# A change to a kernel

A Trainium2 kernel in raw Bass. Each change is traced through the code before it is run; then its result is given, and at the end why.

## The inputs

The reference program's inputs, by name, type and shape:

~~~text
x: float32 [2, 512, 128]
cond_256: float32 [2, 32]
L0_cond_rms_w: float32 [128]
L0_cond_wg_W: float32 [128, 8]
L0_cond_wg_b: float32 [8]
L0_cond_gg_W: float32 [32, 8]
L0_cond_gg_b: float32 [8]
L0_cond_W1: float32 [8, 128, 256]
L0_cond_b1: float32 [8, 256]
L0_cond_W2: float32 [8, 256, 256]
L0_cond_b2: float32 [8, 256]
L0_cond_W3: float32 [8, 256, 128]
L0_cond_b3: float32 [8, 128]
L0_ffn_q_w: float32 [128, 128]
L0_ffn_q_b: float32 [128]
L0_ffn_k_w: float32 [128, 64]
L0_ffn_k_b: float32 [64]
L0_ffn_v_w: float32 [128, 64]
L0_ffn_v_b: float32 [64]
L0_ffn_o_w: float32 [128, 128]
L0_ffn_o_b: float32 [128]
L0_ffn_router_w: float32 [128, 8]
L0_ffn_router_b: float32 [8]
L0_ffn_w1: float32 [8, 128, 256]
L0_ffn_b1: float32 [8, 256]
L0_ffn_w2: float32 [8, 256, 128]
L0_ffn_b2: float32 [8, 128]
L1_cond_Wqkv: float32 [384, 128]
L1_cond_bqkv: float32 [384]
L1_cond_Wout: float32 [128, 128]
L1_cond_bout: float32 [128]
L1_cond_Wc1: float32 [128, 160]
L1_cond_bc1: float32 [128]
L1_cond_Wc2: float32 [16, 128]
L1_cond_bc2: float32 [16]
L1_cond_We1: float32 [128, 32]
L1_cond_be1: float32 [128]
L1_cond_We2: float32 [128, 128]
L1_cond_be2: float32 [128]
L1_cond_ln_g: float32 [128]
L1_cond_ln_b: float32 [128]
L1_ffn_router_w: float32 [16, 128]
L1_ffn_router_b: float32 [16]
L1_ffn_w1: float32 [16, 128, 512]
L1_ffn_b1: float32 [16, 512]
L1_ffn_w2: float32 [16, 512, 128]
L1_ffn_b2: float32 [16, 128]
~~~

## The kernel

This version passes the check below. Parts that the changes do not touch are left out, as marked.

~~~python
import concourse.bass as bass
from concourse import mybir
from contextlib import ExitStack
P = 128
B, S, D = 2, 512, 128
TPB = S // P
NT = B * TPB
EA, MA = 8, 256
EB, MB = 8, 256
EC, MC = 16, 512
CAP = 160
WA = 4 * MA + 4
GA = ((1, 4), (4, 8))
NTA = tuple(2 * (b - a) + EA - 1 for a, b in GA)
S0 = EA + 3
S1 = S0 + NTA[0]
NIA = S1 + NTA[1]
RING, YRING = 6, 4
NSLOT = EC * CAP
NST = NSLOT // P
ROW = D + 1
NPAIR = 2 * B * S
H = 16
HPG = 4
NG = H // HPG
SL = 32
VW = 16
HD = (4, 8)
FC = MC // P
CD = 32
FI = 0.3 * 0.7
ON_CHIP = tuple((L, G) for L in range(2) for G in (0, 1, 2, 4))
NSEL = 3
WB = 4 * MB // 2 + 2
# ... lines 35 to 41 stand in the diff
         ("steps", TPB), ("lower", EA * EA), ("tile_at", EC), ("before", P)]
LATE = [("wqk0", P), ("bqk0", 1), ("wv0", H * HD[0]), ("bv0", H * HD[0]), ("wo0", P), ("bo0", 1),
        ("rb_w", EB), ("rb_b", EB), ("b2b", P),
        ("wq1", P), ("wk1", P), ("wv1", P), ("bq1", 1), ("bk1", 1), ("bv1", P),
        ("wc1x", P), ("wc1c", P), ("bc1", 1), ("wc2", H), ("bc2", H),
        ("we1", P), ("be1", 1), ("we2", P), ("be2", P), ("ln_g", P), ("ln_b", P), ("pe", S),
        ("wout", P), ("bout_col", 1), ("bout", P), ("rc_w", EC), ("rc_b", EC),
        ("b1c", EC * FC), ("b2c", EC), ("ones", P), ("minus", 1), ("pair", 2 * NT)]
def places(fields):
    at, out = 0, {}
    for name, n in fields:
        out[name] = (at, at + n)
        at += n
    return out, at
EARLY_AT, EARLY_N = places(EARLY)
LATE_AT, LATE_N = places(LATE)
def build(nc, x_tok_d, xT_d, early_d, late_d, sel_d, wa_d, wb_d, wc_d, out_d):
    F32, F32R, BF16, U32 = mybir.dt.float32, mybir.dt.float32r, mybir.dt.bfloat16, mybir.dt.uint32
    ALU, ACT, AX = mybir.AluOpType, mybir.ActivationFunctionType, mybir.AxisListType
    ctx = ExitStack()
    with ctx:
        def sb(name, shape, dt=F32):
            return ctx.enter_context(nc.sbuf_tensor(name, shape, dt))
        def sem(name):
            return ctx.enter_context(nc.semaphore(name))
        packed_d = nc.dram_tensor("packed_rows", [NSLOT, ROW], F32, kind="Internal").ap()
        x_put_d = [nc.dram_tensor(f"x_pairs{g}", [NTB * P, D], F32, kind="Internal").ap() for g in range(2)]
        x_put_d = [x_put_d[g] for g in (0, 1, 1, 0)]
        y_put_d = [nc.dram_tensor(f"y_pairs{g}", [NTG[g] * P, D], F32, kind="Internal").ap() for g in range(4)]
        pair_d = nc.dram_tensor("result_pairs", [NPAIR, D], F32, kind="Internal").ap()
        parts_d = [[[nc.dram_tensor(f"{kind}_parts{L}{b}", [H, 3, HD[L], S], F32, kind="Internal").ap() for kind in "qk"]
                    for b in range(B)] for L in range(2)]
        REGIONS = (("xT_yT", 2 * B * S), ("wa", EA * WA), ("wb", EB * WB), ("wc_late", EC // 2 * 2 * MC),
                   ("work", 4608))
        with ExitStack() as once:
            f32_at = {name: once.enter_context(nc.sbuf_tensor(name, [P, n], F32)) for name, n in REGIONS}
        f32r_at = {name: sb(name + "_r", [P, n], F32R) for name, n in REGIONS}
        x_tok = sb("x_tok", [P, NT, D])
        xT_yT = f32_at["xT_yT"][:, :].rearrange("p (k s) -> p k s", k=2)
        xT, yT = xT_yT[:, 0, :], xT_yT[:, 1, :]
        mlaT = xT
        early = sb("early", [P, EARLY_N])
        late = sb("late", [P, LATE_N])
        sel0 = sb("sel0", [P, NSEL, 4, P], F32R)
        sel1 = f32r_at["wc_late"][:, 4096:4096 + NSEL * 4 * P].rearrange("p (n w s) -> p n w s", n=NSEL, w=4)
        sel = (sel0[:, :, :, :], sel1)
        wa = f32_at["wa"][:, :].rearrange("p (e n) -> p e n", e=EA)
        wb = f32_at["wb"][:, :].rearrange("p (e n) -> p e n", e=EB)
        wc_late = f32_at["wc_late"][:, :].rearrange("p (e n) -> p e n", e=EC // 2)
        wc = [wa[:, e, 0:2 * MC] if e < EC // 2 else wc_late[:, e - EC // 2, :] for e in range(EC)]
        ident_r = sb("ident_r", [P, P], F32R)
        wgs = sb("wgs", [P, EA])
        gbias = sb("gbias", [P, B, EA])
        ssq = sb("ssq", [P, NT])
        rstd = sb("rstd", [P, NT])
        lg = sb("lg", [P, NT, EC])
        pr = sb("pr", [P, NT, EC])
        rmx = sb("rmx", [P, NT])
        rsm = sb("rsm", [P, NT])
        top8 = sb("top8", [P, NT, 8])
        idx8 = sb("idx8", [P, NT, 8], U32)
        idxf = sb("idxf", [P, NT, 2])
        oh = sb("oh", [P, 2, NT, EC])
        cw = sb("cw", [P, NT, EA])
        c0 = sb("c0", [P, NT, D])
        work = f32_at["work"]
        to_pack = work[:, 0:2 * NT * ROW].rearrange("p (k t c) -> p k t c", k=2, t=NT)
        y = to_pack[:, 0, :, 0:D]
        squares = work[:, 0:NT * D].rearrange("p (t d) -> p t d", d=D)
        cwT = work[0:EA, 4096:4608]
        OT, aoT, tT = work[:, 3072:3584], work[:, 3584:4096], work[:, 4096:4608]
        h1_a = work[:, 1024:1792].rearrange("p (i c s) -> p i c s", i=3, c=2)
        y_a = work[:, 1792:2304].rearrange("p (i d) -> p i d", i=YRING)
        h2_a = work[:, 2304:3072].rearrange("p (i c s) -> p i c s", i=3, c=2)
        xpT = work[:, 3072:4096].rearrange("p (i s) -> p i s", i=8)
        y_dense = yT.rearrange("p (e d) -> p e d", d=D)
        back_a = [work[:, 0:6 * D].rearrange("p (t k d) -> p t k d", k=2, d=D),
                  yT.rearrange("p (t k d) -> p t k d", k=2, d=D)]
        wa_ring = f32_at["wc_late"][:, 0:RING * WA].rearrange("p (r n) -> p r n", r=RING)
        wa_space = f32_at["wa"][:, :]
# ... lines 122 to 134 left out
        NV = B * TPB * H * VW
        v_c = sb("v_c", [P, NV + S])
        vaug = v_c[:, 0:NV].rearrange("p (b t h v) -> p b t h v", b=B, t=TPB, h=H)
        cT = v_c[:, NV:NV + S]
        Kp = sb("Kp", [P, 3, HPG, S], F32R)
        Ks = sb("Ks", [P, 2, S])
        over = cT[:, 0:32].rearrange("p (e t) -> p e t", e=EA)
        tiles_of, first_at = cT[:, 32:40], cT[:, 40:48]
        below = cT[:, 64:128].rearrange("p (e f) -> p e f", e=EA)
        rank = cT[:, 128:160].rearrange("p (t e) -> p t e", t=TPB)
        picked = cT[:, 160:224].rearrange("p (k t e) -> p k t e", k=2, t=TPB)
        ends, expert_f = cT[0:1, 224:232], cT[0:1, 232:248]
        past = cT[0:1, 256:384].rearrange("p (i e) -> p i e", e=EA)
# ... lines 148 to 167 left out
        coh = sb("coh", [P, TPB, H])
# ... lines 169 to 191 left out
        SLOTS = {"p2": (2, 3), "p3": (3, 4), "p4": (4, 5), "p5": (5, 6),
                 "m0": (0, 1), "m1": (1, 2), "s0": (2, 4), "s1": (4, 6), "pv": (6, 7), "mi": (7, 8)}
        full = {s: sem("full_" + s) for s in SLOTS}
        taken = {s: sem("taken_" + s) for s in SLOTS}
        def ps(s):
            a, b = SLOTS[s]
            return PS[:, a, :] if b == a + 1 else PS[:, a:b, :]
        x_in, xT_in, early_in, late_in, sel_in = (sem(n) for n in ("x_in", "xT_in", "early_in", "late_in", "sel_in"))
        sel1_in = sem("sel1_in")
        wa_in = [sem(f"wa_in{e}") for e in range(EA)]
        wb_in = sem("wb_in")
        wc_in = [sem(f"wc_in{q}") for q in range(4)]
        consts_r, consts_b = sem("ident_r_ready"), sem("bf16_consts")
        zero_ready, pool_clear, clear0 = sem("zero_ready"), sem("pool_clear"), sem("cleared")
        ssq_done, var_done, sd_done = sem("ssq_done"), sem("var_done"), sem("sd_done")
        gate_w_ready = sem("gate_w_ready")
        shifted, expd, cw_ready = sem("logits_shifted"), sem("logits_expd"), sem("cw_ready")
        dve_chain = sem("dve_chain")
        oha_ready, put_a_ready, ring_set = sem("oha_ready"), sem("put_a_ready"), sem("ring_set")
        x_put, y_got = ([sem(f"{n}{g}") for g in range(4)] for n in ("x_rows_put", "y_rows_got"))
        xp_in = [[sem(f"xp_in{g}_{q}") for q in range(TPB)] for g in range(4)]
        y_out = [sem(f"y_rows_out{r}") for r in range(YRING)]
        c0_ready, keys_clear, keys_set = sem("c0_ready"), sem("keys_clear"), sem("keys_set")
        x_clear = [sem(f"x_rows_clear{g}") for g in range(2)]
        c1_ready = sem("c1_ready")
        field_rT, field_var, field_sd, field_fp = sem("field_rT"), sem("field_var"), sem("field_sd"), sem("field_fp")
        field_mx, field_exp = sem("field_mx"), sem("field_exp")
        H_done, MP_ready, pv_read = sem("high_parts"), sem("maxima_placed"), sem("exps_used")
        parts_out, Kp_set = sem("parts_out"), sem("Kp_set")
        queries_in, keys_in = [sem(f"queries_in{i}") for i in range(3)], [sem(f"keys_in{i}") for i in range(2)]
        coh_e, x_cond_set = sem("coh_expd"), sem("x_plus_cond")
        ohb_ready = sem("ohb_ready")
        gdiff, gexp = sem("gate_difference"), sem("gate_exp")
        put_ready, back_ready, pack_ready = sem("put_ready"), sem("back_ready"), sem("rows_to_pack")
        ZEROED = 16 * (NST // 4 + NPAIR // P // 4)
        zeroed, putted, pk_in = sem("packed_zeroed"), sem("rows_put"), [sem(f"packed_in{q}") for q in range(NST // 4)]
        eo_out, got_in = sem("results_out"), [sem(f"results_in{c}") for c in range(NT // 2)]
        out_ready, out_done = sem("out_ready"), sem("out_done")
        def ea(name):
            a, b = EARLY_AT[name]
            return early[:, a:b]
        def la(name):
            a, b = LATE_AT[name]
            return late[:, a:b]
        ident = ea("ident")
        filled_at = {}
        def wait_full(eng, key):
            s, n = filled_at[key]
            eng.wait_ge(full[s], n)
            return ps(s)
        def wait_taken(eng, key):
            s, n = filled_at[key]
            eng.wait_ge(taken[s], n)
        NGB = B * NG
        STEPS = NGB * TPB
        def maxima_at(i, place):
            n = 3 if i in (TPB - 1, TPB) else 2
            first = 2 * (i + TPB + 1) + (0 if i < TPB else 1 if i == TPB else 2)
            return [divmod(h, 2) for h in (range(first, first + 1) if place == 0 else range(first + 1, first + n))]
        PARTS_OUT, STACK_IN = 16 * 6, 16 * HPG
        LOADED = [(L, G) for L in range(2) for G in range(NGB) if (L, G) not in ON_CHIP]
        PLACED = sorted(LOADED + [(0, 4), (1, 1), (1, 2), (1, 4)])
        def queries_at(L, G):
            return STACK_IN * sum(1 for at in LOADED[:LOADED.index((L, G)) + 1] if at[1] % 3 == G % 3)
        def jobs(L, i, place):
            G, kt = divmod(i, TPB)
            if place == 0:
                return ({1: [("stackQ", 2)], 4: [("sum_a", 1, 0)], 8: [("stackQ", 4)]},
                        {4: [("sum_b", 1, 0)], 9: [("stackQ", 4)]})[L].get(i, []) + {2: [("turn", G - 1)] * (G > 0),
                                                                  3: [("maxT", G + 1)] * (G + 1 < NGB)}.get(kt, [])
            out = ({4: [("sum_a", 1, 1)], 5: [("cT", 1)], 6: [("qk", 1, 0)], 7: [("stackK", 4)], 9: [("v", 1)]},
                   {1: [("vsum", 0)], 4: [("sum_b", 1, 1)], 5: [("cT", 1)], 6: [("qk", 1, 0)], 7: [("qk", 1, 1)],
                    8: [("stackK", 4)], 10: [("tanh", 1)], 11: [("coh", 1)], 13: [("v", 1)], 14: [("vsum", 1)]})[L].get(i, [])
            mid = NG * TPB
            out += ({mid + 3: [("aoT", 0)], mid + 4: [("proj", 0)], mid + 5: [("mrow", 0), ("logits", 0)],
                     mid + 7: [("count_a", 2)], mid + 9: [("gates_b", 0)], mid + 12: [("weightsT", 0), ("ring", 0), ("ring", 1)],
                     mid + 13: [("bias", 0), ("ring", 2), ("ring", 3)], mid + 14: [("ring", 4), ("ring", 5)]},
                    {mid + 5: [("aoT", 0)], mid + 6: [("proj", 0)], mid + 9: [("y", 0)],
                     STEPS - 6: [("logits", 0)], STEPS - 4: [("count", 0)]})[L].get(i, [])
            return out
# ... lines 272 to 286 stand in the diff
        def item_b(n):
            return n if 0 <= n < NTB else n - GAP_B if NTB + GAP_B <= n < 2 * NTB + GAP_B else None
        a_jobs = {(1, 0): [("count_a", 0)], (3, 2): [("count_a", 1)], (5, 2): [("gates_a",)],
                  (S0 - 2, 1): [("xp", 0, 0)], (S0 + 1, 1): [("xp", 0, 1)], (S0 + 5, 1): [("xp", 0, 2)],
                  (S0 + 9, 1): [("xp", 0, 3)], (S1 - 3, 0): [("xp", 1, 0)], (S1 + 1, 1): [("xp", 1, 1)],
                  (S1 + 5, 1): [("xp", 1, 2)], (S1 + 9, 1): [("xp", 1, 3)],
                  (12, 2): [("weightsT_a", 0)], (13, 2): [("bias_a", 0)], (14, 2): [("weightsT_a", 1)],
                  (15, 2): [("bias_a", 1)], (13, 0): [("field", 0)], (15, 0): [("field", 1)], (17, 0): [("field_sd",)],
                  (18, 0): [("field_fp",)], (20, 0): [("field", 2)], (22, 0): [("field", 3)], (22, 2): [("field_exp",)],
                  (24, 0): [("field_norm",)],
                  **{(16 + k, 2): [("dense_a", 2 * k), ("dense_a", 2 * k + 1)] for k in range(EA // 2)},
                  (34, 0): [("sum_a", 0, None)], (34, 2): [("cT", 0)], (35, 2): [("qk", 0, 0), ("v", 0)],
                  (36, 2): [("stackK", 0), ("stackQ", 0), ("stackK2", 0)],
                  (37, 2): [("max", 0, 0), ("max", 0, 1), ("stackK", 1), ("stackK2", 1)],
                  (38, 2): [("max", 1, 0), ("max", 1, 1), ("stackQ", 1)],
                  (39, 2): [("max", 2, 0), ("max", 2, 1), ("stackK", 2), ("stackK2", 2)],
                  (40, 2): [("max", 3, 0), ("max", 3, 1), ("place", 0), ("max", TPB, 0), ("maxT", 0), ("max", TPB, 1)]}
        WARM_A = {(38, "max"): 1, (39, "max"): 3, (40, "max"): 3, (40, "maxT"): 3}
        A_ONLY = ("count_a", "gates_a", "xp", "weightsT_a", "bias_a", "field", "field_sd", "field_fp", "field_exp",
                  "field_norm", "dense_a", "sum_a")
        def live(n):
            return 0 <= n < EA or S0 <= n < NIA
        def h2_by_vector(n):
            return S0 <= n < NIA - 4
        def item_a(n):
            if n < EA:
                return None, n
            return (0, n - S0) if n < S1 else (1, n - S1)
        def xp_at(g, i):
            return 4 * ((TPB * g + i // 4) % 2) + i % 4
        def weights_of(n):
            return wa[:, n, :] if n < EA else wa_ring[:, (n - S0) % RING, :]
        NQ = NST // 4
        ROWS, EO_ROWS = 4 * P, 2 * P
        c_steps, pks, eos = [], 0, 0
        for e in range(-1, EC):
            while pks * ROWS < min(e + 3, EC) * CAP and (pks * ROWS < (e + 2) * CAP or e >= 0):
                c_steps.append(("pk", pks))
                pks += 1
            if e + 1 < EC:
                c_steps.append(("h1", e + 1))
            while (eos + 1) * EO_ROWS <= e * CAP:
                c_steps.append(("eo", eos))
                eos += 1
            if e >= 0:
                c_steps.append(("out", e))
        c_steps += [("eo", k) for k in range(eos, 2 * NQ)]
        block = ctx.enter_context(nc.Block())
        @block.tensor
        def _(pe):
            fills = {s: 0 for s in SLOTS}
            mm = nc.tensor.matmul
            def claim(key, s):
                if fills[s]:
                    pe.wait_ge(taken[s], fills[s])
                fills[s] += 1
                filled_at[key] = (s, fills[s])
                return ps(s)
            def filled(last, key):
                last.then_inc(full[filled_at[key][0]], 1)
            in_turn = {"on": False, "n": 0}
            def spot(usual):
                if not in_turn["on"]:
                    return usual
                in_turn["n"] += 1
                return ("m0", "m1", "mi")[in_turn["n"] % 3]
            def transposes(key, s, tiles, n=P, k=P):
                p = claim(key, s)
                for i, t in enumerate(tiles):
                    last = nc.tensor.transpose(p[0:n, i * P:i * P + k] if k == P else p[0:n, i * k:(i + 1) * k],
                                               t, ident[0:k, 0:k])
                filled(last, key)
            def warm(n, s):
                for _ in range(n):
                    mm(ps(s), ident_r[:, :], Kp[:, 0, 0, :], start=True, stop=True)
            def keep_warm(n):
                pe.wait_ge(taken["m0"], fills["m0"])
                for _ in range(n):
                    mm(ps("m0"), Qs[:, 0, 0:P], Kp[:, 0, 0, :], start=True, stop=True)
            def field(step):
# ... lines 367 to 383 left out
            def attention(L):
                hd = HD[L]
                src = c0 if L == 0 else x1
                def cT_(b):
                    pe.wait_ge((c0_ready, c1_ready)[L], b + 1)
                    transposes((L, "cT", b), spot("mi"), [src[:, b * TPB + t, :] for t in range(TPB)])
                def qk(b, i):
                    wait_taken(pe, (L, "cT", b))
                    w = la("wqk0") if L == 0 else la(("wq1", "wk1")[i])
                    filled(mm(claim((L, "qk", b, i), spot("mi")), w, cT, start=True, stop=True), (L, "qk", b, i))
                def v(b):
                    wait_taken(pe, (L, "cT", b))
                    p = claim((L, "v", b), spot("mi"))
                    for t in range(TPB):
                        last = mm(p[:, t * P:t * P + H * hd], cT[:, t * P:(t + 1) * P], la("wv0" if L == 0 else "wv1"),
                                  start=True, stop=True)
                    filled(last, (L, "v", b))
                def tanh(b):
                    filled(mm(claim(("tanh", b), spot("mi")), la("wc1x"), cT, start=True, stop=True), ("tanh", b))
                def coh_(b):
                    wait_taken(pe, ("tanh", b))
                    p = claim(("coh", b), spot("mi"))
                    for t in range(TPB):
                        last = mm(p[:, t * H:(t + 1) * H], tT[:, t * P:(t + 1) * P], la("wc2"), start=True, stop=True)
                    filled(last, ("coh", b))
# ... lines 409 to 414 left out
                def stack(G, i):
                    if (G, i) == (0, 0):
                        pe.wait_ge((sel_in, sel1_in)[L], 16)
                    wait_taken(pe, (L, "qk", G // NG, L))
# ... lines 419 to 524 left out
                def job(name, *at):
                    if name in ("stackK", "stackQ"):
                        stack(at[0], ("stackK", "stackQ").index(name))
                    elif name == "max":
                        maxima(*at)
                    elif name not in ("stackK2", "place", "sum_a", "sum_b", "gates_b", "ring"):
                        {"y": y_, "logits": logits, "count": count, "weightsT": lambda b: weightsT("b", b),
                         "bias": lambda b: bias("b", b, la("b2b")), "cT": cT_, "qk": qk, "v": v, "tanh": tanh,
                         "coh": coh_, "vsum": vsum_, "turn": turn, "mrow": mrow, "count_a": count_a, "xp": xp,
                         "maxT": place_maxima, "aoT": aoT_, "proj": proj}[name](*at)
# ... lines 535 to 569 left out
            def a_h1(n):
# ... lines 571 to 574 left out
                else:
                    pe.wait_ge(ring_set, n - S0 + 1)
                    wait_taken(pe, ("xp", g, i // 4))
# ... lines 578 to 605 left out
            def xp(g, q):
                pe.wait_ge(xp_in[g][q], 16)
                transposes(("xp", g, q), "mi" if g < 2 else ("m0", "m1")[q % 2],
# ... lines 609 to 625 left out
            def a_job(name, *at):
                if name in A_ONLY:
                    if name in ("count_a", "xp", "field", "weightsT_a", "bias_a"):
                        {"count_a": count_a, "xp": xp, "field": field, "weightsT_a": lambda b: weightsT("a", b),
# ... lines 630 to 649 left out
            def b_h1(m):
                g, i = 2 + m // NTB, m % NTB
                pe.wait_ge(ring_set, sum(NTA) + m + 1)
                wait_taken(pe, ("xp", g, i // 4))
# ... lines 654 to 670 left out
            xp(2, 0)
# ... lines 672 to 727 left out
        def _(act):
# ... lines 729 to 774 left out
            def xp(g, q):
                p = wait_full(act, ("xp", g, q))
                n, a = min(4 * q + 4, NTG[g]) - 4 * q, xp_at(g, 4 * q)
                to = (xpT if g < 2 else xTb)[:, a:a + n, :].rearrange("p i s -> p (i s)")
                A(to, p[:, 0:n * P], ACT.Copy).then_inc(taken[filled_at["xp", g, q][0]], 1)
            def attention(L):
                def cT_(b):
                    p = wait_full(act, (L, "cT", b))
                    A(cT, p, ACT.Copy).then_inc(taken[filled_at[(L, "cT", b)][0]], 1)
                def qk(b, i):
                    p = wait_full(act, (L, "qk", b, i))
# ... lines 786 to 789 left out
                def tanh(b):
                    p = wait_full(act, ("tanh", b))
                    A(tT, p, ACT.Tanh, bias=bc1c[:, b:b + 1]).then_inc(taken[filled_at[("tanh", b)][0]], 1)
                def coh_(b):
                    wait_taken(act, ("coh", b))
                    A(coh[:, :, :], coh2[:, b, :, :], ACT.Exp, scale=-1.0).then_inc(coh_e, 1)
                def stackK(G, half):
# ... lines 797 to 809 left out
                def stackQ(G):
# ... lines 811 to 839 left out
                def mrow(b):
                    p = wait_full(act, ("mrow", b))
                    if b:
                        act.wait_ge(x_put[2], 16 * 2 * TPB)
# ... lines 844 to 848 left out
                def job(name, *at):
                    if name in ("stackK", "stackK2"):
                        stackK(at[0], int(name == "stackK2"))
                    elif name in ("cT", "qk", "tanh", "coh", "stackQ", "maxT", "aoT", "proj", "mrow", "gates_b", "count", "xp"):
                        {"mrow": mrow, "gates_b": gates_b, "xp": xp, "count": count, "cT": cT_, "qk": qk, "tanh": tanh, "coh": coh_,
                         "stackQ": stackQ, "maxT": shifted_queries, "aoT": aoT_, "proj": proj}[name](*at)
# ... lines 855 to 870 left out
            def a_job(name, *at):
                if name not in A_ONLY:
                    first["job"](name, *at)
                elif name in ("gates_a", "xp", "field", "field_sd", "field_exp"):
                    {"gates_a": gates_a, "xp": xp, "field": field, "field_sd": field_sd_, "field_exp": field_exp_}[name](*at)
# ... lines 876 to 904 left out
            xp(2, 0)
# ... lines 906 to 935 left out
        def _(dve):
# ... lines 937 to 959 left out
            V.tensor_copy(before_b[:, :], ea("before")).then_inc(consts_b, 1)
# ... lines 961 to 1044 left out
            def sum_b(b, part):
# ... lines 1046 to 1144 left out
            def attention(L):
                hd = HD[L]
                def qk(b, i):
                    p = wait_full(dve, (L, "qk", b, i))
# ... lines 1149 to 1151 left out
                    V.scalar_tensor_tensor(lo[:, :], p, bias, hi[:, :], ALU.add, ALU.subtract).then_inc(
                        taken[filled_at[(L, "qk", b, i)][0]], 1)
# ... lines 1154 to 1162 left out
                def coh_(b):
                    p = wait_full(dve, ("coh", b))
                    V.tensor_tensor(coh2[:, b, :, :], p[:, 0:TPB * H].rearrange("p (t h) -> p t h", h=H),
                                    la("bc2").unsqueeze(1).to_broadcast([P, TPB, H]), ALU.add).then_inc(
                        taken[filled_at[("coh", b)][0]], 1)
                def vsum_(b):
# ... lines 1169 to 1172 left out
                    link(V.tensor_scalar(coh[:, :, :], coh[:, :, :], 1e-8 / (1.0 - FI), (1.0 + 1e-8) / (1.0 - FI),
                                         ALU.mult, ALU.add))
                    link(V.reciprocal(coh2[:, b, :, :], coh[:, :, :]))
# ... lines 1176 to 1183 left out
                def place(G):
# ... lines 1185 to 1258 left out
                def job(name, *at):
                    if name == "max":
                        maxima(*at)
                    elif name == "place":
                        place(*at)
                    elif name in ("logits", "count", "weightsT", "bias", "qk", "v", "coh", "vsum", "turn", "y", "sum_a", "sum_b",
                                  "count_a", "gates_b", "ring"):
                        {"sum_b": sum_b, "count_a": places_a, "gates_b": gates_b, "ring": lambda m: ring_b(m, expert_b(m)), "y": y_, "logits": logits, "count": count, "weightsT": lambda b: weightsT("b", b),
                         "bias": lambda b: bias("b", b, x1), "qk": qk, "v": v, "coh": coh_, "vsum": vsum_,
                         "sum_a": sum_a, "turn": norm}[name](*at)
                def main():
                    for i in range(STEPS):
                        G, kt = divmod(i, TPB)
                        if kt == TPB - 2 and 0 < G < NGB - 1:
                            place(G + 1)
# ... lines 1274 to 1279 left out
                        if i == TPB - 2:
                            place(1)
# ... lines 1282 to 1359 left out
        def _(sp):
# ... lines 1361 to 1373 left out
            def rows_in(g):
                sp.wait_ge(x_put[g], 16 * 2 * (GA[g][1] - GA[g][0] if g < 2 else TPB))
# ... lines 1376 to 1388 left out
            def parts(L, b):
                first = HPG * min(G % NG for l, G in LOADED if (l, G // NG) == (L, b))
                if L == 0:
                    sp.wait_ge(H_done, b + 1)
                    wait_taken(sp, (0, "qk", b, 0))
                    n = H * HD[0]
                    sources = [[t[n * i:n * (i + 1), :] for t in (qH, qL)] for i in range(2)]
                else:
                    for i in range(2):
                        sp.wait_ge(H_done, B + 2 * b + i + 1)
                        wait_taken(sp, (1, "qk", b, i))
# ... lines 1400 to 1477 left out
        @block.gpsimd
        def _(pool):
            blank = ao[:, :, :].rearrange("p t d -> p (t d)")
            nc.gpsimd.memset(blank[:, 0:D], 0.0).then_inc(zero_ready, 1)
            nc.gpsimd.memset(blank[:, D:ROW], float(2 * NPAIR)).then_inc(zero_ready, 1)
            nc.gpsimd.memset(blank[:, ROW:], 0.0).then_inc(zero_ready, 1)
            nc.gpsimd.memset(Kp[:, :, :, :].rearrange("p a j s -> p (a j s)").bitcast(F32), 0.0).then_inc(keys_clear, 1)
            nc.gpsimd.memset(Qs[:, :, :].rearrange("p a s -> p (a s)").bitcast(F32), 0.0).then_inc(keys_set, 1)
            nc.gpsimd.memset(Ks[:, :, :].rearrange("p a s -> p (a s)"), 0.0).then_inc(keys_set, 1)
            nc.gpsimd.memset(MP[:, :, :, :].rearrange("p a j s -> p (a j s)").bitcast(F32), 0.0)
            nc.gpsimd.memset(vaug[:, :, :, :, :], 0.0).then_inc(pool_clear, 1)
            pool.wait_ge(pool_clear, 1)
            nc.gpsimd.memset(vaug[:, :, :, :, HD[0]:HD[0] + 1], 1.0).then_inc(clear0, 1)
            pool.wait_ge(x_in, 16)
            for g in range(2):
                pool.wait_ge(x_clear[g], 16)
                pool.wait_ge(put_a_ready, g + 1)
                for t in range(*GA[g]):
                    for k in range(2):
                        pool.indirect_dma_start(out=x_put_d[g],
                                                out_offset=bass.IndirectOffsetOnAxis(ap=put_a[:, k, t:t + 1], axis=0),
                                                in_=x_tok[:, t, :], in_offset=None, bounds_check=NTA[g] * P - 1,
                                                oob_is_err=False).then_inc(x_put[g], 16)
            pool.dma_start(sel0[:, :, :, :].rearrange("p n w s -> p (n w s)"), sel_d[:, 0:NSEL * 4 * P]).then_inc(sel_in, 16)
            pool.wait_ge(keys_set, 2)
            pool.wait_ge(clear0, 1)
            for j in range(HPG):
                nc.gpsimd.memset(Ks[SL * j:SL * j + 2, :, :], -1.0).then_inc(keys_set, 1)
            def place_keys(L, groups):
                for G in groups:
                    n = PLACED.index((L, G))
                    if (L, G) in LOADED:
                        loads = sum(1 for at in LOADED[:LOADED.index((L, G)) + 1] if PLACED.index(at) % 2 == n % 2)
                        pool.wait_ge(keys_in[n % 2], STACK_IN * loads)
                    else:
                        wait_taken(pool, (L, "stack", G, 0))
                    if G >= 3:
                        wait_full(pool, (L, "s", TPB * (G - 3) + TPB - 1, 1))
                    elif L:
                        wait_full(pool, (0, "s", TPB * (NGB - 3 + (G - NGB) % 3) + TPB - 1, 1))
                    for j in range(HPG):
                        rows = slice(SL * j, SL * (j + 1))
                        nc.gpsimd.tensor_copy(Kp[rows, G % 3, j, :], Ks[rows, n % 2, :]).then_inc(Kp_set, 1)
                        pool.wait_ge(Kp_set, HPG * n + j + 1)
            def rows_back(g, t):
                to = back_a[g][:, t - GA[g][0], :, :] if g < 2 else back_b[g - 2][:, t % TPB, :, :]
                for k in range(2):
                    pool.indirect_dma_start(out=to[:, k, :], out_offset=None, in_=y_put_d[g],
                                            in_offset=bass.IndirectOffsetOnAxis(ap=put_a[:, k, t:t + 1], axis=0),
                                            bounds_check=NTG[g] * P - 1, oob_is_err=False).then_inc(y_got[g], 16)
            for g in range(2):
                for r in range(YRING):
                    pool.wait_ge(y_out[r], 16 * len(range(r, sum(NTA[:g + 1]), YRING)))
                if g:
                    pool.wait_ge(c0_ready, 1)
                for t in range(*GA[g]):
                    rows_back(g, t)
            pool.wait_ge(keys_set, 2 + HPG)
            for g in range(2):
                pool.wait_ge(y_got[g], 16 * 2 * (GA[g][1] - GA[g][0]))
            place_keys(0, [3])
            pool.wait_ge(c0_ready, 2)
            nc.gpsimd.tensor_tensor(x1[:, :, :], x_tok[:, :, :], c0[:, :, :], ALU.add).then_inc(x_cond_set, 1)
            pool.dma_start(sel1.rearrange("p n w s -> p (n w s)"), sel_d[:, NSEL * 4 * P:]).then_inc(sel1_in, 16)
            place_keys(0, range(4, NGB))
            def rows_out(b):
                pool.wait_ge(put_a_ready, 2 + b + 1)
                wait_taken(pool, ("mrow", b))
                for q in range(TPB):
                    pool.wait_ge(xp_in[1 - b][q], 16)
                for t in range(TPB):
                    for k in range(2):
                        pool.indirect_dma_start(out=x_put_d[2 + b],
                                                out_offset=bass.IndirectOffsetOnAxis(
                                                    ap=put_a[:, k, b * TPB + t:b * TPB + t + 1], axis=0),
                                                in_=mla_rows[:, t, :], in_offset=None, bounds_check=NTB * P - 1,
                                                oob_is_err=False).then_inc(x_put[2 + b], 16)
            def results_back(b):
                for r in range(YRING):
                    pool.wait_ge(y_out[r], 16 * len(range(r, sum(NTG[:2 + b + 1]), YRING)))
# ... lines 1558 to 1565 stand in the diff
            pool.wait_ge(y_got[3], 16 * 2 * TPB)
            nc.gpsimd.tensor_copy(to_pack[:, :, :, D], la("pair").rearrange("p (k t) -> p k t", k=2)
                                  ).then_inc(pack_ready, 1)
            pool.wait_ge(pack_ready, 1)
            place_keys(1, range(3, NGB))
            for b in range(B):
                T = slice(b * TPB, (b + 1) * TPB)
                wait_taken(pool, ("y", b))
                nc.gpsimd.tensor_copy(to_pack[:, 1, T, 0:D], y[:, T, :]).then_inc(pack_ready, 1)
                pool.wait_ge(put_ready, b + 1)
                pool.wait_ge(pack_ready, b + 2)
                for t in range(b * TPB, (b + 1) * TPB):
                    for k in range(2):
                        pool.indirect_dma_start(out=packed_d,
                                                out_offset=bass.IndirectOffsetOnAxis(ap=put_at[:, k, t:t + 1], axis=0),
                                                in_=to_pack[:, k, t, :], in_offset=None, bounds_check=NSLOT - 1,
                                                oob_is_err=False).then_inc(putted, 16)
            for q in range(2 * NQ):
                pool.wait_ge(back_ready, q // 2 + 1)
                wait_taken(pool, ("eo", q))
                for t in (2 * q, 2 * q + 1):
                    pool.indirect_dma_start(out=pair_d,
                                            out_offset=bass.IndirectOffsetOnAxis(ap=back_at[:, t:t + 1], axis=0),
                                            in_=eo_tok[:, t, :], in_offset=None, bounds_check=NPAIR - 1,
                                            oob_is_err=False).then_inc(eo_out, 16)
def kernel(**inputs):
    import numpy as np
    import concourse.bacc as bacc
    from concourse.bass_utils import run_bass_kernel_spmd
    a = {k: np.asarray(v) for k, v in inputs.items()}
    f4 = np.float32
    def rows(m):
        m = np.asarray(m, f4)
        out = np.zeros((P, m.shape[1]), f4)
        out[:m.shape[0]] = m
        return out
    def rep(v):
        return np.broadcast_to(np.asarray(v, f4).reshape(1, -1), (P, v.size))
    def cols(v):
        return np.asarray(v, f4).reshape(-1, P).T
    x = a["x"].reshape(B * S, D)
    cond = a["cond_256"]
    q_w = a["L0_ffn_q_w"].reshape(D, H, D // H)[:, :, :HD[0]].reshape(D, H * HD[0])
    q_b = a["L0_ffn_q_b"].reshape(H, D // H)[:, :HD[0]].reshape(-1)
    wqkv, bqkv = a["L1_cond_Wqkv"], a["L1_cond_bqkv"]
    wc1 = a["L1_cond_Wc1"]
    s_, e_ = np.arange(S, dtype=f4), np.arange(0, D, 2, dtype=f4)
    inv = f4(10000.0) ** np.repeat(e_ / f4(D), 2)
    early = {
        "wg": a["L0_cond_wg_W"], "rms": cols(a["L0_cond_rms_w"]), "gg": rows(a["L0_cond_gg_W"]),
        "cond_rep": rows(np.repeat(cond.T[:, :, None], P, axis=2).reshape(CD, B * P)),
        "wg_b": rep(a["L0_cond_wg_b"]), "gg_b": rep(a["L0_cond_gg_b"]),
        "steps": rep(P * np.arange(TPB, dtype=f4)), "lower": rep(P * np.tril(np.ones((EA, EA), f4), -1)),
        "tile_at": rep(P * np.arange(EC, dtype=f4)), "before": np.triu(np.ones((P, P), f4), 1),
        "b3a": rows(a["L0_cond_b3"]),
        "cond": rows(cond.T), "iota": rep(np.arange(EC, dtype=f4)), "ident": np.eye(P, dtype=f4),
    }
    minus = np.zeros((P, 1), f4)
    for j in range(HPG):
        minus[SL * j:SL * j + 2] = -1.0
    late = {
        "wqk0": np.concatenate([q_w, a["L0_ffn_k_w"]], 1), "bqk0": cols(np.concatenate([q_b, a["L0_ffn_k_b"]])),
        "wv0": a["L0_ffn_v_w"], "bv0": rep(a["L0_ffn_v_b"]), "wo0": a["L0_ffn_o_w"], "bo0": cols(a["L0_ffn_o_b"]),
        "rb_w": a["L0_ffn_router_w"], "rb_b": rep(a["L0_ffn_router_b"]),
        "b2b": rows(a["L0_ffn_b2"]),
        "wq1": wqkv[0:D].T, "wk1": wqkv[D:2 * D].T, "wv1": wqkv[2 * D:3 * D].T,
        "bq1": cols(bqkv[0:D]), "bk1": cols(bqkv[D:2 * D]), "bv1": rep(bqkv[2 * D:3 * D]),
        "wc1x": wc1[:, :D].T, "wc1c": rows(wc1[:, D:].T), "bc1": cols(a["L1_cond_bc1"]),
        "wc2": a["L1_cond_Wc2"].T, "bc2": rep(a["L1_cond_bc2"]),
        "we1": rows(a["L1_cond_We1"].T), "be1": cols(a["L1_cond_be1"]), "we2": a["L1_cond_We2"].T,
        "be2": rep(a["L1_cond_be2"]), "ln_g": rep(a["L1_cond_ln_g"]), "ln_b": rep(a["L1_cond_ln_b"]),
        "pe": np.sin(s_[:, None] / inv[None, :]).T,
        "wout": a["L1_cond_Wout"].T, "bout_col": cols(a["L1_cond_bout"]), "bout": rep(a["L1_cond_bout"]),
        "rc_w": a["L1_ffn_router_w"].T, "rc_b": rep(a["L1_ffn_router_b"]),
        "b1c": cols(a["L1_ffn_b1"]), "b2c": cols(a["L1_ffn_b2"]),
        "ones": np.ones((P, P), f4), "minus": minus,
        "pair": (2 * (np.arange(NT)[None, None, :] * P + np.arange(P)[:, None, None])
                 + np.arange(2)[None, :, None]).reshape(P, 2 * NT).astype(f4),
    }
    sel = np.zeros((P, 2 * NSEL, 4, P), f4)
    for at, (L, G) in enumerate((L, G) for L in range(2) for G in range(NSEL)):
# ... lines 1647 to 1677 left out
~~~

## The check

Each version is built for the chip and then run in the instruction-level simulator with its race detector on. The run must end, and the outputs must be finite and agree with the reference within bounds. A version can fail by a data race, a semaphore race, a deadlock, NaN or inf, wrong values, a read of memory that it has not written, or a refusal by the build. The simulator fills memory that was never written with NaN and refuses most reads of bytes that still belong to an earlier tile.

## Change 1, to the kernel above

~~~diff
--- before.py
+++ after.py
@@ -35,7 +35,7 @@
 NTB = 2 * TPB + EB - 1
 NTG = NTA + (NTB, NTB)
 RINGB = 6
-GAP_B = 2
+GAP_B = 8
 LOOPS_B = 2 * NTB + GAP_B + 2
 EARLY = [("wg", EA), ("rms", 1), ("gg", EA), ("cond_rep", B * P), ("wg_b", EA), ("gg_b", EA),
          ("b3a", P), ("cond", B), ("iota", EC), ("ident", P),
@@ -272,15 +272,15 @@
         LATE_B = {(1, 0): [("turn", NGB - 1)], (2, 1): [("aoT", B - 1)], (4, 0): [("proj", B - 1)],
                   (5, 0): [("mrow", B - 1), ("logits", B - 1)], (8, 0): [("count_a", 3)], (11, 0): [("gates_b", B - 1)],
                   (12, 0): [("weightsT", B - 1)], (13, 0): [("bias", B - 1)]}
-        XP_B = {(2, 1): [("xp", 2, 1)], (6, 1): [("xp", 2, 2)], (10, 1): [("xp", 2, 3)], (16, 2): [("xp", 3, 0)],
-                (18, 1): [("xp", 3, 1)], (22, 1): [("xp", 3, 2)], (26, 1): [("xp", 3, 3)]}
-        NEXT_B = {(24, 0): [("sum_b", 0, None)], (24, 2): [("cT", 0)], (25, 2): [("qk", 0, 0)], (26, 0): [("qk", 0, 1)],
-                  (27, 0): [("stackK", 0), ("stackK2", 0)], (27, 2): [("stackQ", 0), ("stackK", 1)],
-                  (28, 0): [("stackQ", 1), ("v", 0)], (28, 2): [("max", 0, 0), ("max", 0, 1)],
-                  (29, 0): [("stackK", 2)], (29, 2): [("max", 1, 0), ("max", 1, 1)],
-                  (30, 0): [("stackQ", 2)], (30, 2): [("max", 2, 0), ("max", 2, 1)],
-                  (32, 0): [("max", 3, 0), ("max", 3, 1), ("tanh", 0)], (32, 2): [("place", 0), ("max", TPB, 0), ("coh", 0)],
-                  (33, 2): [("maxT", 0), ("max", TPB, 1)]}
+        XP_B = {(2, 1): [("xp", 2, 1)], (6, 1): [("xp", 2, 2)], (10, 1): [("xp", 2, 3)], (22, 2): [("xp", 3, 0)],
+                (24, 1): [("xp", 3, 1)], (28, 1): [("xp", 3, 2)], (32, 1): [("xp", 3, 3)]}
+        NEXT_B = {(16, 2): [("sum_b", 0, None), ("cT", 0)], (17, 2): [("qk", 0, 0)], (18, 0): [("qk", 0, 1)],
+                  (19, 0): [("stackK", 0), ("stackK2", 0)], (19, 2): [("stackQ", 0), ("stackK", 1)],
+                  (20, 0): [("stackQ", 1), ("v", 0)], (20, 2): [("max", 0, 0), ("max", 0, 1)],
+                  (21, 0): [("stackK", 2)], (21, 2): [("max", 1, 0), ("max", 1, 1)],
+                  (22, 0): [("stackQ", 2)], (24, 2): [("max", 2, 0), ("max", 2, 1)],
+                  (26, 0): [("max", 3, 0), ("max", 3, 1)], (28, 2): [("place", 0), ("max", TPB, 0)],
+                  (30, 2): [("maxT", 0), ("max", TPB, 1)], (38, 0): [("tanh", 0)], (38, 2): [("coh", 0)]}
         def fill_jobs(n, place):
             at = (n, place)
             return [(0, k) for k in LATE_B.get(at, [])] + [(0, k) for k in XP_B.get(at, [])] + [(1, k) for k in NEXT_B.get(at, [])]
@@ -1558,8 +1558,8 @@
                 for t in range(b * TPB, (b + 1) * TPB):
                     rows_back(2 + b, t)
             rows_out(0)
+            results_back(0)
             rows_out(1)
-            results_back(0)
             place_keys(1, [1, 2])
             results_back(1)
             pool.wait_ge(zeroed, ZEROED)
~~~

### Trace

1. The diff, in order.
- `GAP_B = 8`: changes `LOOPS_B` and `item_b`, so it moves layer 0's second batch (group 3) later.
- `XP_B`: moves `("xp", 3, q)`, which touches slots m0/m1, `xTb` and `xp_in[3]`.
- `NEXT_B`: moves layer 1's start (`sum_b`, cT, qk, stacks, v, max, place, maxT) earlier and tanh/coh later. It touches `x1`, `cT`, `Ks`, `Kp`, `coh2`, `tT` and PSUM slots.
- Pool: `results_back(0)` now precedes `rows_out(1)`. This touches `y_out`, `y_got[2]`, `x_put[3]`, `x_put_d[3]` and `mla_rows`.

2. Loop numbers. `NTB` = 8 + 8 - 1 = 15. `LOOPS_B` = 30 + 8 + 2 = 40, so n runs 0..39. `item_b(n)` gives n for 0..14, None for 15..22, and n - 8 for 23..37, which is 15..29. All 30 items appear once. The two extra trips suggest that work on an item ends two loops after its h1: item 14 at n=16 and item 29 at n=39. The largest job key, (38, 2), lies inside the range, so no job is dropped.

3. Is each `xp` before its use and after the last use of its columns? `xp_at(3,0)` = 4*((12+0)%2) = 0, so `xp(3,0)` fills columns 0..3 of `xTb`, last held by items 8..11 from `xp(2,2)`. At (22,2) those h1 products are long issued, and item 15's h1 is at 23. `xp(3,1)` at (24,1) fills columns 4..7 for item 19 at n=27; the old users are items 12..14. `xp(3,2)` at (28,1) refills columns 0..3 after items 15..18 (n=23..26), before item 23 at n=31. `xp(3,3)` at (32,1) refills 4..6 after items 19..22 (n=27..30), before item 27 at n=35. The Activation copy waits `wait_full(act, ("xp", g, q))`, set by a transpose that TensorE runs after those matmuls; the Trainium skill says MATMULs complete in program order. All four are sound.

4. Does `sum_b` still have its data? At (16,2) it needs group 2's rows. Its body (from line 1046) is left out. On Pool, `results_back(0)` waits `y_out[r]` for `range(r, 45, 4)`: 12, 11, 11 and 11 completions, which cover items 0..44 and thus all of group 2. It then issues 8 gathers, each raising `y_got[2]` by 16, 128 in all. Those waits cover group 2 and need none of group 3's 15 items, so the earlier position is possible.

5. Could TensorE block before producing item 14's result? `cT_` waits `pe.wait_ge((c0_ready, c1_ready)[L], b + 1)` in place 2 of n=16. If place 2 came before item 14's last product, or if VectorE ran `sum_b` before evacuating it, the loop would close on itself. Lines 654 to 670 and the engines' loops are left out. The printed facts are that the drain ends at n=16 and the job sits in the last place named there. That is tight, but no printed line shows a cycle.

6. Pool order, `rows_out(1)`. It waits `put_a_ready` >= 4, `mrow` of batch 1 taken, and `xp_in[0][q]`. Count_a 3 is at (8,0), gates_b at (11,0), and mrow at (5,0); none needs `y_got[2]`. Activation's mrow waits `act.wait_ge(x_put[2], 16 * 2 * TPB)`, fed by `rows_out(0)`, still first on the queue. So neither call before it depends on `rows_out(1)` through these lines.

7. Does the swap close a cycle through Sync? The new edge is `y_out` of group 2, then `results_back(0)`, then `rows_out(1)`, then `x_put[3]`, then `rows_in(3)` with `sp.wait_ge(x_put[g], ...)`. If Sync performed `rows_in(3)` before it sent out group 2's last y rows, it would wait for itself. The order of those calls, lines 1400 to 1477, is left out and cannot be read here. With the y rows first, `rows_out(1)` runs after n=16 and the loads arrive before PE needs `xp(3,0)` at (22,2). This remains the largest open risk.

8. Does the earlier gather overwrite bytes that `rows_out(1)` still reads? `back_b` is declared out of sight. In the old order the gathers followed the scatters with no wait on `x_put[3]`, and the Trainium skill says that DMAs sharing a queue are not ordered. An overlap of `back_b[0]` with `mla_rows` would therefore already have been an unordered pair unless the y rows ordered it, and group 2's y rows do not depend on `x_put[3]`. The swap adds no overlap. In DRAM, `rows_out(1)` writes `x_put_d[3]`, the same tensor as `x_put_d[0]`, still guarded by `xp_in[0]`; the gather reads `y_put_d[2]`, a different tensor.

9. Is `y_out` ambiguous now that layer 1 work lies between groups? Item 45 has ring index 45 % 4 = 1, like item 41. In the new order group 3 needs `x_put[3]`, issued after Pool's `y_out` waits, so item 45's increment cannot help meet them. The wait becomes stricter.

10. Layer 1 keys. `place_keys(1, [1, 2])` waits `wait_taken(pool, (L, "stack", G, 0))`, fed by stackK 1 at (19,2) and stackK 2 at (21,0). It also waits on layer 0 scores: for G=1, 5 + (1-8)%3 = 7; for G=2, 5 + 0 = 5. Both belong to layer 0's finished steps. `PLACED` gives (1,1) n=5 and (1,2) n=6, so `Ks` planes 1 and 0. The call precedes `results_back(1)`, so it does not wait for group 3's results. `rows_out(1)` before it has its inputs by n=11.

11. Job order among the moved entries. sum_b, cT, qk 0, qk 1, stacks, then max 0..3, place, max TPB and maxT keep their relative order. stackQ 2 at (22,0) still precedes max 2, now (24,2). `qk` waits `wait_taken(pe, (L, "cT", b))`, with cT at (16,2) before (17,2). `fill_jobs` is shared, so all engines see one order, and `claim` waits on `taken` before refilling a slot.

12. cT and tanh. `cT` shares bytes with `over`, `rank`, `picked` and `expert_f`; their last printed use is count_a 3 at (8,0), with gates_b at (11,0), before (16,2). tanh at (38,0) still reads batch 0's `cT`: cT of batch 1 is a job of step 5 in layer 1's attention. coh at (38,2) waits `wait_taken(pe, ("tanh", b))`, and `("vsum", 0)` at attention step 1 comes after both. `tT` holds work columns 4096..4607, as does `cwT`, last used in the loop by bias at (13,0).

13. Weighing. The loop arithmetic, the `xTb` reuse, the semaphore counts and the job order hold. The possible fault met first would be a hang at n=16, through Sync's hidden order or the hidden place of item 14's drain; neither is shown by a printed line. The riskiest new access is the early gather of `y_put_d[2]`, closed by `pool.wait_ge(y_out[r], 16 * len(range(r, sum(NTG[:2 + b + 1]), YRING)))`. The forecast is a narrow pass, with deadlock as the chief alternative.

Verdict before the run: it passes the check (chance of passing: 52 in 100).

### Result

The version failed with a data race.

~~~text
RaceCondition: Serialization hazard (Pool instruction with Q7 core 2 reading SBUF partitions 32-47 then Pool instruction with Q7 core 0 reading SBUF partitions 32-47): the earlier instruction completes at semaphore $158 >= 128 and engine Pool has only waited for $158 >= 0 when the current instruction issues; two Q7 cores both reading, or both writing, the same 16 SBUF partitions at the same time can corrupt data and hang the Pool engine (seen on trn2 hardware). Make the Pool engine wait for the earlier instruction's completion before it issues the current one.
Earlier instruction:
I-7499 :  PL DMACopy out=[dt.float32@x_pairs0_set:[[128, 1920], [1, 128]]] in=[dt.float32@work_set+2688:[[4608, 128], [1, 128]], dt.uint32@put_a_set+15:[[16, 128], [1, 1]], R[Pool_val_1919_7497]] queue=qPoolDynamic mode=Copy oob_is_err=False cce_op=AluOpType.bypass single_packet=False ant_dge_precooked=False  update:S[x_rows_put3]+=16
Current instruction:
I-7504 :  PL TensorCopy wait:S[Kp_set]>=21 out=[dt.float32r@Kp_set+199168:[[6144, 32], [1, 512]]] in=[dt.float32@Ks_set+33280:[[1024, 32], [1, 512]]]  update:S[Kp_set]++1
~~~

## Trying a fix

The message pairs two Pool instructions. I-7499 is the last scatter of `rows_out(1)`: `put_a` column 15 is k=1, t=7, and its updates bring `x_put[3]` to 16 * 2 * TPB = 128. I-7504 is the copy in `place_keys(1, [1, 2])`: Kp_set>=21 is 4*5+0+1, and Ks offset 33280 is row 32, plane 1, so n=5, j=1. Core 2 may still read partitions 32-47 when core 0, counted from start partition 32, reads them. Nothing in `place_keys` waits for `x_put[3]`. Formerly stackK 1 at (27,2) likely followed the loads behind `xp(3,0)` at (16,2), which need the scatters. `NEXT_B` moved stackK 1 to (19,2) and `XP_B` moved `xp(3,0)` to (22,2), losing that indirect order. Pool must wait for 128 before the copies. Placing the wait after `rows_out(1)` keeps both moves. `results_back(0)` is likely covered through `sum_b`, and `place_keys(0, [3])` already follows explicit waits.

~~~diff
--- before.py
+++ after.py
@@ -1561,4 +1561,5 @@
             results_back(0)
             rows_out(1)
+            pool.wait_ge(x_put[3], 16 * 2 * TPB)
             place_keys(1, [1, 2])
             results_back(1)
~~~

All eight scatters are issued before the new wait, and each adds 16, so 128 is reached without any later Pool instruction and no cycle is added. The copies then start after every scatter has completed. No space or count changes. The remaining risk is a second fault from the earlier layer 1 work, in left-out waits on `work`, `back_b` or the stacked keys, that the first report hid. A pass is somewhat more likely than not. Chance of passing: 66 in 100.

The patched version passed the check.

The patch passed, so the forecast held; it was not run on a chip. It cures the fault: Pool now has all eight completions on `x_put[3]` before its next compute instruction. Given up is any overlap of those scatters with the key copies and Pool work queued behind them; the change stays whole. That `sum_b` covers `results_back(0)` rests on left-out lines and no separate run.

## Why change 1 failed

The message gives the deciding rule: Pool must wait for the earlier instruction's completion when different Q7 cores may read the same 16 partitions. Queue order does not supply that wait. Before the change the protection was likely indirect, from `rows_in(3)` through `xp_in[3]` and TensorE's `("xp", 3, 0)` to the stack that `place_keys` awaits. A chip would be at risk: the hazard is real on trn2, and the message names corrupt data and hangs.

The trace in hindsight. Step 10 examined this very call, `place_keys(1, [1, 2])`, and checked only whether its waits could be met. It assumed that a copy may follow eight unfinished scatters on the same engine. It never set the cores of `Ks[rows, n % 2, :]`, starting at `SL * j`, beside those of the scatters, whose operands `mla_rows[:, t, :]` and the column of `put_a` both span all partitions; the message does not say which of the two core 2 reads.

Step 3 placed `xp(3,0)` at (22,2), and step 10 placed stackK 1 at (19,2). Comparing the two with the old (16, 2) and (27, 2) would have shown that the stack wait had likely lost its link to `x_put[3]`. Steps 6 and 7 traced `rows_out(1)` only for deadlock.

Step 8 closed partly on what the old order already did, about DMA against DMA, and did not ask about the compute copies after them. Its ordering rule is also too broad: within one ring a later packet's write does come after an earlier packet's read, while a read after an earlier write is not ordered. So, had `back_b[0]` overlapped `mla_rows`, the swap could have lost an order that the old sequence had in part, and step 8 could not dismiss that case from the old order alone. The hang at n=16 that step 13 ranked first did not occur: the patched version keeps that order and schedule and ran through in the simulator. The `PLACED` indices are right. The `y_out` totals of steps 4 and 9 are not: `NTA` is (13, 15), so `sum(NTG[:3])` is 43, the counts are 11, 11, 11 and 10, and group 3 begins with item 43 at ring index 3. The conclusion that these waits cover group 2 and need nothing of group 3 stands.

To carry over. When a change moves jobs around a Pool instruction, look for an earlier Pool instruction that may still be running and that reads, or writes, the same 16 partitions as the later one through a different Q7 core, as when the two start at different partitions. Check that the waits before the later one still imply the earlier one's completion, which for a DMA is its full semaphore count, indirect chains through other engines included.
